# A change to a kernel

A Trainium2 kernel in raw Bass. Each change is traced through the code before it is run; then its result is given, and at the end why.

## The inputs

From the reference program:

~~~python
kernel_name = 'mk_vit_tower_d4_tok_img768_r4_b3973d'
~~~

The reference program's inputs, by name, type and shape:

~~~text
x: float32 [16, 3, 96, 96]
L0_tok_W: float32 [192, 768]
L0_tok_b: float32 [192]
L0_tok_pos: float32 [1, 36, 192]
L0_attn_W_attn: float32 [192, 576]
L0_attn_b_attn: float32 [576]
L0_attn_W_proj: float32 [192, 192]
L0_attn_b_proj: float32 [192]
L0_ffn_router_w: float32 [192, 8]
L0_ffn_router_b: float32 [8]
L0_ffn_w1: float32 [8, 192, 512]
L0_ffn_w2: float32 [8, 192, 512]
L0_ffn_w3: float32 [8, 512, 192]
L1_attn_qkv_w: float32 [576, 192]
L1_attn_proj_w: float32 [192, 192]
L1_attn_proj_b: float32 [192]
L1_ffn_qkv_w: float32 [192, 2304]
L1_ffn_qkv_b: float32 [2304]
L1_ffn_q_norm_w: float32 [64]
L1_ffn_q_norm_b: float32 [64]
L1_ffn_k_norm_w: float32 [64]
L1_ffn_k_norm_b: float32 [64]
L1_ffn_wg_w: float32 [192, 10]
L1_ffn_wg0_w: float32 [192, 2]
L1_ffn_wg1_w: float32 [192, 2]
L1_ffn_proj_w: float32 [768, 192]
L1_ffn_proj_b: float32 [192]
L2_attn_gamma: float32 [192]
L2_attn_beta: float32 [192]
L2_attn_w_qkv: float32 [192, 2304]
L2_attn_w_out: float32 [768, 192]
L2_attn_b_out: float32 [192]
L2_ffn_w_router: float32 [8, 192]
L2_ffn_expert_bias: float32 [8]
L2_ffn_Wg: float32 [8, 384, 192]
L2_ffn_Wu: float32 [8, 384, 192]
L2_ffn_Wd: float32 [8, 192, 384]
L2_ffn_sg: float32 [384, 192]
L2_ffn_su: float32 [384, 192]
L2_ffn_sd: float32 [192, 384]
L3_attn_Wq: float32 [192, 192]
L3_attn_bq: float32 [192]
L3_attn_Wk: float32 [192, 192]
L3_attn_bk: float32 [192]
L3_attn_Wv: float32 [192, 192]
L3_attn_bv: float32 [192]
L3_attn_Wo: float32 [192, 192]
L3_attn_bo: float32 [192]
L3_ffn_router_w: float32 [16, 192]
L3_ffn_w1: float32 [192, 3072]
L3_ffn_w2: float32 [3072, 192]
~~~

## The kernel

This version passes the check below. Parts that the changes do not touch are left out, as marked.

~~~python
from contextlib import ExitStack
import numpy as np
import concourse.bass as bass
from concourse import mybir
ALU = mybir.AluOpType
ACT = mybir.ActivationFunctionType
F32 = mybir.dt.float32
BF16 = mybir.dt.bfloat16
X = mybir.AxisListType.X
B, N, C = 16, 36, 192
NC_ = 2
CR = (128, C - 128)
CB = (CR[0], CR[1] + 1)
TP = 96
NG = B * N // TP
TAU = 3
HB = 8
HN = HB * N
NB = N // TAU
TOKF = 768 // 128
# ... lines 21 to 23 left out
class Attn:
    def __init__(self, name, heads_of_group, dim, slot, stride, token_major, rope=False, qk_norm=False,
# ... lines 26 to 32 left out
        self.mask, self.gated, self.double_ln = mask, gated, double_ln
# ... lines 34 to 37 left out
        self.units = 2 * self.ng
        self.paired = dim == 16 and not token_major
        self.lag = 1 if token_major else 0
        self.first_out = max(self.ng + self.lag + 4, self.units + 1 if token_major else 0)
    def unit(self, u):
        return u % self.ng, u // self.ng
class Moe:
# ... lines 45 to 51 stand in the diff
    def unit(self, u):
        return u // self.per, u // self.chunks % 2, u % self.chunks
    def expert(self, u):
        s, _, ch = self.unit(u)
        return self.owner[s * self.chunks + ch]
    def weighted(self, u):
        return self.expert(u) < self.experts
    def at(self, i):
        n = i - (self.units - 2 * self.per)
        if n < 0:
            return i
        half, slot, ch = n // (2 * self.chunks), n // self.chunks % 2, n % self.chunks
        return self.units - 2 * self.per + slot * self.per + half * self.chunks + ch
    def place(self, u):
        return next(i for i in range(self.units) if self.at(i) == u)
    def half_end(self, j):
        return self.units - (1 - j) * 2 * self.chunks
    def run(self, i):
        return sum(self.starts_run(v) for v in range(i + 1)) - 1
    def starts_run(self, i):
        u, before = self.at(i), self.at(i - 1) if i else 0
        return i == 0 or (self.expert(u), self.unit(u)[1]) != (self.expert(before), self.unit(before)[1])
A0 = Attn("l0a", 3, 16, 32, N, True, rope=True, mask="causal")
A1 = Attn("l1f", 2, 64, 64, N, True, qk_norm=True, gated=True)
A2 = Attn("l2a", 2, 64, 64, N, False, double_ln=True)
# ... lines 77 to 83 stand in the diff
A0.then, A1.then, A2.then, A3.then = M0, None, M2, M3
UNIT0 = {a.name: sum(x.units for x in ATTNS[:i]) for i, a in enumerate(ATTNS)}
TM0 = {A0.name: 0, A1.name: A0.units}
V0 = {a.name: sum(2 * x.vpieces for x in ATTNS[:i]) for i, a in enumerate(ATTNS)}
MU0 = {m.name: sum(x.units for x in MOES[:i]) for i, m in enumerate(MOES)}
MS0 = {m.name: sum(x.slots for x in MOES[:i]) for i, m in enumerate(MOES)}
SG0 = {M0.name: 0, M2.name: M0.units}
AM0 = {m.name: sum(x.weighted(u) for x in MOES[:i] for u in range(x.units)) for i, m in enumerate(MOES)}
SLOTS = [(m, s) for m in MOES for s in range(m.slots)]
RING = 2
PARTS = 9
WG_ = 1024
GRP = 14
STAGES = [("attn", A0), ("moe", M0), ("grid", None), ("attn", A1), ("attn", A2), ("moe", M2), ("attn", A3), ("moe", M3)]
XT0_N = [2 * sum(1 for k, a in STAGES[:i] if k != "attn" or a.tm) for i in range(len(STAGES))]
# ... lines 99 to 104 stand in the diff
def pieces(a, i):
    n = 4 if a.tm else 3
    return range(a.vpieces * (i - 1) // n, a.vpieces * i // n) if 1 <= i <= n else ()
def second_half(stage, a):
    return {A0: 3, A1: 4, A2: 6, A3: 3}[a]
# ... lines 110 to 117 left out
    return sum(SLOTS[i][0].per for i in range(n + 1))
# ... lines 119 to 123 left out
def bass_vit_tower(nc, t, out):
    with ExitStack() as ctx:
        def sb(name, shape, dt=F32):
            return ctx.enter_context(nc.sbuf_tensor(name, shape, dt))
        def sem(name):
            return ctx.enter_context(nc.semaphore(name))
        PS = ctx.enter_context(nc.psum_tensor("PS", [128, 8, 512], F32))
# ... lines 131 to 134 left out
        def Y(g):
            return PS[0:TP, (2, 2, 3, 0, 0, 1)[g], (g % TAU % 2) * C:(g % TAU % 2 + 1) * C]
        H = sb("H", [TP, NG, C])
        XN = sb("XN", [TP, NG, 256])
        XT = sb("XT", [128, NC_, B * N])
        ACC = sb("ACC", [128, NG, C])
        BIG = sb("BIG", [128, TOKF * B * N])
        OT = sb("OT", [128, 6 * B * N])
# ... lines 143 to 151 left out
        nhalf = sb("nhalf", [128, 16])
# ... lines 153 to 178 left out
        rl = sb("rl", [128, 4, 16 * 16])
# ... lines 180 to 182 left out
        maxp = sb("maxp", [TP, NG])
        top8 = sb("top8", [TP, NG, 8])
# ... lines 185 to 192 left out
        with ExitStack() as place:
            def sb1(name, shape, dt=F32):
                return place.enter_context(nc.sbuf_tensor(name, shape, dt))
            QB = [sb1(f"QB{r}", [128, HB, 128]) for r in range(2)]
            KS = [sb1(f"KS{r}", [128, HN]) for r in range(2)]
            VS = sb1("VS", [128, HB, 768])
            ES = [sb1(f"ES{r}", [128, HN]) for r in range(2)]
            PN = [sb1(f"PN{r}", [128, HB, VW]) for r in range(2)]
# ... lines 201 to 207 stand in the diff
            return af(m, m.at(m.half_end(j) - 1 - part))
        def weight(m, e, j):
            if m is M2:
                flat = wqkv["l1f"][:, :, :].rearrange("p c f -> p (c f)")
            elif e < 6:
                flat = BIG
# ... lines 214 to 227 left out
        S = {n: sem(n) for n in (
            "in_first", "in_const", "gu_in0", "gu_in1", "dn_in0", "dn_in1", "out_written", "h_out",
            "centred", "patch_summed", "pads",
            "ln_stats", "ln_rstd", "ln_normed", "ln_turned", "xt0_ready", "xt1_ready", "xv0_ready", "xv1_ready",
# ... lines 232 to 238 stand in the diff
            "comb_made", "ct_ready", "ct_sb", "cb_ready", "cb_sb0", "cb_sb1", "f_sb", "ysum_ready",
            "grid_ready", "grid_sb", "grid_product", "grid_s", "grid_e", "grid_o", "grid_turned", "grid_osb",
# ... lines 241 to 252 left out
        def xt_copy(copy, c, j, grid):
            k, cols = CR[c], slice(HN * j, HN * (j + 1))
# ... lines 255 to 263 left out
        def turned(j, c, lo, hi):
            return PS[lo:hi, 4 + 2 * j + c, 0:HN]
# ... lines 266 to 282 left out
        def _(sp):
            for k in range(TOKF):
                sp.dma_start(WTOK[:, k, :], t["wtok"][:, k, :]).then_inc(in_patch[k], 16)
                sp.dma_start(BIG[:, k * B * N:(k + 1) * B * N], t["patch"][:, k, :]).then_inc(in_patch[k], 16)
            def qkv(a):
                for c in range(NC_):
                    sp.dma_start(wqkv[a.name][0:CB[c], c, :], t[f"wqkv_{a.name}_{c}"]).then_inc(in_att[a.name], 16)
# ... lines 290 to 336 left out
            for j in range(2):
                sp.wait_ge(S["h_out"], j + 1)
                sp.dma_start(out.rearrange("b n f -> (b n) f").rearrange("(j p t) f -> j p (t f)", j=2, t=TAU)[j],
                             H[:, TAU * j:TAU * (j + 1), :].rearrange("p t f -> p (t f)")).then_inc(S["out_written"], 16)
            sp.wait_ge(S["out_written"], 32)
        @block.tensor
        def _(pe):
            mm, tr = nc.tensor.matmul, nc.tensor.transpose
            def turn(k, j):
                moe = STAGES[k][0] == "moe"
                for tau in range(TAU):
                    if tau == 0:
                        pe.wait_ge(S["ln_normed"], 2 * k + j + 1)
                    for c in range(NC_):
                        x = XN[:, TAU * j + tau, c * 128:c * 128 + CR[c]]
                        last = tr(PS[0:CR[c], 4 + 2 * j + c, tau * TP:(tau + 1) * TP], x, cst[0:TP, 0:TP])
                        if moe and c:
                            last = mm(PS[64:128, 5 + 2 * j, tau * TP:(tau + 1) * TP], x, cst[0:TP, 0:TP],
                                      start=True, stop=True)
                last.then_inc(S["ln_turned"], 1)
            def wait_xt(k, j):
                pe.wait_ge(S["xt0_ready"], XT0_N[k] + j + 1)
                pe.wait_ge(S["xt1_ready"], 2 * k + j + 1)
            def wait_xv(a, j):
                pe.wait_ge(S["xv0_ready"], 2 * XV_N[a.name] + j + 1)
# ... lines 362 to 370 stand in the diff
            def moe(m, stage):
                u0, mi = MU0[m.name], MOES.index(m)
                def hidden(u):
                    s, j, ch = m.unit(u)
                    U, r, cols = u0 + u, s % RING, slice(HN * j, HN * (j + 1))
                    if ch == 0 and j == 0:
                        pe.wait_ge(S["gu_lo"], 2 * (slot_index(m, s) + 1))
# ... lines 378 to 385 stand in the diff
                        o = PS[:, 2 * k + u % 2, 0:HN]
                        w = slice((k * m.chunks + ch) * 128, (k * m.chunks + ch + 1) * 128)
                        mm(o, WH[r][:, 0, w], XH[:, cols], start=True, stop=False)
                        mm(o, WH[r][:, 0, w], XL[:, cols], start=False, stop=False)
                        mm(o, WL[r][:, 0, w], XH[:, cols], start=False, stop=False)
                        mm(o, WH[r][:, 1, w], X1[:, cols], start=False, stop=False)
                        last = mm(o, WL[r][:, 1, w], X1[:, cols], start=False, stop=True)
# ... lines 393 to 400 left out
                def spread(e, j, bank):
                    mm(PS[:, bank, 0:HN], picks(m, e), CT[:, HN * j:HN * (j + 1)],
                       start=True, stop=True).then_inc(S["cb_ready"], 1)
                def spread_both(e):
                    if e == 0:
                        pe.wait_ge(S["ct_sb"], mi + 1)
                    for j in range(2):
                        if e >= 1:
                            pe.wait_ge(cb_sb[j], 8 * mi + e)
                        spread(e, j, 6 + j)
# ... lines 411 to 417 left out
                def down(i):
# ... lines 419 to 421 left out
                    pe.wait_ge(S["ah_lo"], I + 1)
# ... lines 423 to 433 left out
                    mm(FB(j, 0), W[:, 0:128], lo, start=False, stop=final)
                    mm(FB(j, 1), both, lo, start=False, stop=final).then_inc(S["w3_done"], 1)
                def by_tokens(j):
                    f1, f2 = summed(m, j, 0), summed(m, j, 1)
                    pe.wait_ge(S["f_sb"], 4 * mi + 2 * j + 2)
                    for tau in range(TAU):
                        bank, o = 4 + 2 * j + tau // 2, tau % 2 * C
                        rows = slice(tau * TP, (tau + 1) * TP)
# ... lines 442 to 457 stand in the diff
                        down(u - m.lag)
                    if u - m.lag == m.half_end(0) + 2:
                        by_tokens(0)
                if stage + 1 < len(STAGES):
                    turn(stage + 1, 0)
                by_tokens(1)
            def attention(a, stage):
                u0 = UNIT0[a.name]
                W, P2 = wqkv[a.name], wp[a.name]
                def gate_logits():
# ... lines 468 to 472 left out
                    last.then_inc(S["logits"], 1)
                def token_major(u):
# ... lines 475 to 480 left out
                    if g == 0:
                        wait_xt(stage, j)
# ... lines 483 to 489 left out
                def qk(u):
                    g, j = a.unit(u)
                    U = u0 + u
                    if a.tm:
                        pe.wait_ge(S["tm_done"], TM0[a.name] + u + 1)
                    if a.gated and u == 0:
                        pe.wait_ge(S["r_shift"], 2)
# ... lines 497 to 530 left out
                def scores(u):
                    U = u0 + u
# ... lines 533 to 547 left out
                def turn_probs(u):
                    U = u0 + u
# ... lines 550 to 556 left out
                def mix(u):
                    U = u0 + u
# ... lines 559 to 583 left out
                for i in range(a.units + lag + 4):
# ... lines 585 to 603 left out
                    if i == a.first_out:
                        pe.wait_ge(S["o_sb"], u0 + a.ng)
# ... lines 606 to 611 left out
                    if late == 2:
                        pe.wait_ge(S["o_sb"], u0 + a.units - 2)
# ... lines 614 to 616 left out
                pe.wait_ge(S["s_taken"], u0 + a.units)
                turn(stage + 1, 0)
                pe.wait_ge(S["o_sb"], u0 + a.units)
                output(range(TAU, NG), range(a.ng - 2, a.ng)).then_inc(S["y_ready"], 1)
            def grid_attention(stage):
                pe.wait_ge(in_att["grid"], 48)
                for i in range(NG):
# ... lines 624 to 626 left out
                    if ks == 0:
                        wait_xt(stage, j)
# ... lines 629 to 635 left out
                pe.wait_ge(S["grid_sb"], NG)
# ... lines 637 to 669 left out
        def _(act):
            activation = nc.scalar.activation
            def evac_xt(k, kind, a, j):
# ... lines 673 to 676 left out
                act.wait_ge(S["ln_turned"], 2 * k + j + 1)
                if kind != "attn" or a.tm:
                    xt_copy(copy, 0, j, kind == "grid").then_inc(S["xt0_ready"], 1)
                if kind == "attn":
                    copy(xv_half(0, j, 128).rearrange("k b (m t) -> k t b m", t=TAU),
                         PS[:, 4 + 2 * j, 0:HN].rearrange("k (t b m) -> k t b m", t=TAU, b=HB)).then_inc(S["xv0_ready"], 1)
            def evac_split(k, m, j):
                def copy(o, i):
                    return activation(o, i, ACT.Copy)
                mi, cols = MOES.index(m), slice(HN * j, HN * (j + 1))
                act.wait_ge(S["ln_turned"], 2 * k + j + 1)
                if j == 0:
                    copy(XT[:, 0, cols], turned(j, 0, 0, 128)).then_inc(S["xt0_ready"], 1)
                copy(XT[0:64, 1, cols], turned(j, 1, 0, 64)).then_inc(S["xt1_ready"], 1)
                if j == 1:
                    act.wait_ge(S["xt0_ready"], XT0_N[k] + 2)
                copy(XH[:, cols], turned(j, 0, 0, 128)).then_inc(S["x_high"], 1)
                copy(X1[:, cols], turned(j, 1, 0, 128)).then_inc(S["x1_high"], 1)
            def up_high(m, s, part):
# ... lines 696 to 700 left out
                activation(WH[r][:, part, 0:m.width], RG[r][:, part, 0:m.width], ACT.Copy).then_inc(S["gu_hi"], 1)
            def down_high(m, s):
# ... lines 703 to 706 left out
                activation(DW[r][:, 0:m.chunks, 0:C], RD[r][:, 0:m.chunks * C].rearrange("p (k f) -> p k f", f=C),
                           ACT.Copy).then_inc(S["dn_hi"], 1)
            def moe(m, k):
                u0, mi = MU0[m.name], MOES.index(m)
                def gate(u):
                    U = u0 + u
                    act.wait_ge(S["g_ready"], U + 1)
                    if m.up:
                        if SG0[m.name] + u >= 2:
# ... lines 716 to 723 stand in the diff
                    if m.weighted(u):
                        act.wait_ge(S["am_ready"], mixed(m, i))
                    else:
                        act.wait_ge(S["a_ready"], u0 + u + 1)
                    if I >= PARTS:
                        act.wait_ge(S["w3_done"], I - PARTS + 1)
                    activation(AH[I % PARTS][:, :], af(m, u), ACT.Copy).then_inc(S["ah_hi"], 1)
                def weights_turned():
                    act.wait_ge(S["ct_ready"], mi + 1)
                    e2 = 2 * m.experts
                    activation(CT[0:e2, :].rearrange("p (j n) -> p j n", j=2), PS[0:e2, 4:7:2, 0:HN],
                               ACT.Copy).then_inc(S["ct_sb"], 1)
# ... lines 736 to 754 stand in the diff
                    if u >= m.lag and v == 1 and s < m.slots:
                        down_high(m, s)
                for j in range(2):
# ... lines 758 to 763 stand in the diff
            def attention(a, stage):
                u0 = UNIT0[a.name]
                def keys(u):
                    U = u0 + u
# ... lines 768 to 770 left out
                    if a.tm:
                        o = KS[u % 2][0:a.fq, :].rearrange("f (p t) -> f t p", t=TAU)
                        i = PS[0:a.fq, 1, 0:HN].rearrange("f (t p) -> f t p", t=TAU)
                    else:
                        o, i = KS[u % 2][0:a.fq, :], PS[0:a.fq, 1, 0:HN]
                    if a.paired:
                        if u == 0:
                            act.wait_ge(S["pads"], PADDED.index(a) + 1)
                        for r in range(2):
                            rows = slice(VW * r, VW * r + a.fq)
                            last = activation(KS[u % 2][rows, :].rearrange("f (i r n) -> f i r n", r=2, n=N)[:, :, r],
                                              PS[rows, 1, 0:HN // 2].rearrange("f (i n) -> f i n", n=N), ACT.Copy)
                        last.then_inc(S["k_sb"], 1)
                        for h in range(a.hg):
                            last = activation(QB[u % 2][rows, 0:HB // 2, h * N:(h + 1) * N],
                                              PS[rows, 0, 0:HN // 2].rearrange("f (i n) -> f i n", n=N), ACT.Copy,
                                              scale=mh[rows, h:h + 1])
                        last.then_inc(S["q1_sb"], 1)
                    elif a.qk_norm:
                        activation(o, i, ACT.Identity, bias=qn[:, 3:4], scale=qn[:, 2:3]).then_inc(S["k_sb"], 1)
                    else:
                        activation(o, i, ACT.Copy).then_inc(S["k_sb"], 1)
                def queries(u):
                    U = u0 + u
                    if u == 0:
                        act.wait_ge(S["pads"], PADDED.index(a) + 1)
# ... lines 797 to 805 left out
                def vals(j, p):
                    act.wait_ge(S["v_ready"], V0[a.name] + j * a.vpieces + p + 1)
                    o = 384 * (p % a.vparts)
                    activation(VS[:, 4 * j + p // a.vparts, o:o + 384], PS[:, 4 + 2 * j + p % 2, 0:384],
                               ACT.Copy).then_inc(S["v_sb"], 1)
                def exps(u):
                    U = u0 + u
# ... lines 813 to 815 left out
                def probs_turned(u):
                    U = u0 + u
# ... lines 818 to 820 left out
                    view = lambda x: x.rearrange("p (i r) -> p i r", i=4)[:, :, 0:a.rows]
                    activation(view(PT[u % 2][:, :]), view(PS[:, 4, :]), ACT.Copy).then_inc(S["pt_sb"], 1)
                def outs(u):
                    U = u0 + u
# ... lines 825 to 827 left out
                    activation(OT[0:a.fv, o:o + HN].rearrange("f (i r n) -> f r i n", i=4, r=2),
                               OB[0:a.fv, :, :].rearrange("f r (i n) -> f r i n", i=4), ACT.Copy).then_inc(S["o_sb"], 1)
                def square(u):
# ... lines 831 to 835 left out
                    act.wait_ge(S["qk_ready"], u0 + u - 1)
                    activation(TX[u % 2][:, :], PSF[0:TP, 1024:1024 + TAU * 256], ACT.Copy).then_inc(S["tm_taken"], 1)
                lag = 1 if a.tm else 0
                for i in range(a.units + lag + 4):
# ... lines 840 to 861 left out
                        up_high(a.then, 0, i - 4)
                    if a.then and i == 6:
                        down_high(a.then, 0)
                    if a is A0 and i == 7:
                        activation(selr[:, :], sel[:, 0:24], ACT.Copy)
            def grid_attention(stage):
                for i in range(0, NG):
                    if i == 3:
                        evac_xt(stage, "grid", None, 1)
                    act.wait_ge(S["grid_ready"], i + 1)
                    activation(GQ[:, i * 576:(i + 1) * 576].rearrange("p (n w) -> p n w", n=2),
                               PS[0:TP, 2 * (i % 2):2 * (i % 2) + 2, 0:288], ACT.Copy).then_inc(S["grid_sb"], 1)
                for j in range(2):
                    act.wait_ge(S["grid_s"], j + 1)
                    e = sg1[:, 1, 0:108]
                    activation(e, e, ACT.Exp, scale=0.25).then_inc(S["grid_e"], 1)
                for g in range(NG):
                    act.wait_ge(S["grid_turned"], g + 1)
                    activation(GT[:, 3 * g * TP:3 * (g + 1) * TP], PS[0:64, 4 + g % 2, 0:3 * TP],
                               ACT.Copy).then_inc(S["grid_osb"], 1)
# ... lines 882 to 884 left out
            for i, (kind, arg) in enumerate(STAGES):
                if kind == "moe":
                    moe(arg, i)
                    continue
                y += 1
                evac_xt(i, kind, arg, 0)
                if kind == "attn":
                    act.wait_ge(S["in_const"], 16 * (len(consts) - FIRST))
                    attention(arg, i)
                    continue
                grid_attention(i)
        @block.vector
        def _(dve):
            V = nc.vector
            count = [0]
            def link(ins):
                count[0] += 1
                ins.then_inc(S["dve_step"], 1)
                dve.wait_ge(S["dve_step"], count[0])
            def statistics(n, src, j):
# ... lines 905 to 911 left out
                V.tensor_scalar(var[:, TAU * j:TAU * (j + 1)], mv[:, TAU * j:TAU * (j + 1), 1], EPS, None,
                                ALU.add).then_inc(S["ln_stats"], 1)
# ... lines 914 to 919 left out
            def evac_xt(k, kind, a, j):
# ... lines 921 to 924 left out
                dve.wait_ge(S["ln_turned"], 2 * k + j + 1)
                xt_copy(copy, 1, j, kind == "grid").then_inc(S["xt1_ready"], 1)
                if kind == "attn":
                    dve.wait_ge(S["xt1_ready"], 2 * k + j + 1)
                    V.tensor_copy(xv_half(1, j, CB[1]), XT[0:CB[1], 1, HN * j:HN * (j + 1)].rearrange("k (b n) -> k b n", b=HB)
                                  ).then_inc(S["xv1_ready"], 1)
            def layer_norm(k, j):
# ... lines 932 to 937 stand in the diff
                    link(normalised(n, H, j))
# ... lines 939 to 946 stand in the diff
                if kind != "moe":
                    evac_xt(k, kind, a, 0)
                layer_norm(k, 1)
                if kind != "moe":
                    evac_xt(k, kind, a, 1)
# ... lines 952 to 963 left out
            def split_x(m, j):
                mi, cols = MOES.index(m), slice(HN * j, HN * (j + 1))
                dve.wait_ge(S["x_high"], 2 * mi + j + 1)
                V.tensor_tensor(XL[:, cols], turned(j, 0, 0, 128), XH[:, cols].bitcast(F32),
                                ALU.subtract).then_inc(S["x_split"], 1)
                dve.wait_ge(S["x1_high"], 2 * mi + j + 1)
                V.tensor_tensor(X1[64:128, cols], turned(j, 1, 64, 128), X1[64:128, cols].bitcast(F32),
                                ALU.subtract).then_inc(S["x1_low"], 1)
            def softmax(rows, w, parts, logits, add=None):
                G = w[0]
                view = lambda k, o, n: rl[0:rows, k, 0:G * w[1]].rearrange("p (g e) -> p g e", g=G)[:, :, o:o + n]
# ... lines 975 to 979 left out
            def normalise(rows, w, parts, view, r):
                dve.wait_ge(S["r_exp"], r + 1)
                G = w[0]
                for n_, (o, n) in enumerate(parts):
                    link(V.tensor_reduce(rs[0:rows, n_, 0:G], view(1, o, n), X, ALU.add))
                    link(V.reciprocal(rs[0:rows, n_, 0:G], rs[0:rows, n_, 0:G]))
                    link(V.tensor_tensor(view(2, o, n), view(1, o, n),
                                         rs[0:rows, n_, 0:G].unsqueeze(2).to_broadcast([rows, G, n]), ALU.mult))
            def top_mask(dst, sel, rows, G, E, k):
# ... lines 989 to 991 left out
                other = sel.unsqueeze(2).to_broadcast(cube)
                own = sel.unsqueeze(3).to_broadcast(cube)
                V.tensor_tensor(r1, other, own, ALU.is_gt)
                link(V.tensor_tensor(r2, other, own, ALU.is_equal))
                link(V.tensor_tensor(r2, r2, tri[0:rows, 0:E, 0:E].unsqueeze(1).to_broadcast(cube), ALU.mult))
                link(V.tensor_tensor(r1, r1, r2, ALU.add))
                link(V.tensor_reduce(dst, r1, X, ALU.add))
                link(V.tensor_scalar(dst, dst, float(k), None, ALU.is_lt))
# ... lines 1000 to 1014 stand in the diff
                for g in range(NG):
# ... lines 1016 to 1025 stand in the diff
                    last = V.match_replace(mask[:, g, :], top8[:, g, :], chosen[:, g, :], -2.0e38)
                link(last)
                if m is M0:
                    V.tensor_scalar(CB2[:, :, 0:m.experts], mask, -1.0e38, None, ALU.is_lt).then_inc(S["comb_made"], 1)
                else:
                    link(V.tensor_scalar(mask, mask, -1.0e38, None, ALU.is_lt))
            def router_weights(m, view):
                e = m.experts
                probs, c = view(2, 0, e), view(3, 0, e)
# ... lines 1035 to 1043 left out
            def centre(n):
# ... lines 1045 to 1049 left out
                m = cw[0:CB[c], 4 * n:4 * (n + 1)]
                link(V.tensor_reduce(m, w, X, ALU.add))
                link(V.tensor_scalar(m, m, -1.0 / 64, None, ALU.mult))
                last = V.tensor_tensor(w, w, m.unsqueeze(2).to_broadcast([CB[c], 4, 64]), ALU.add)
                if n == NC_ * A1.ng - 1:
                    last.then_inc(S["centred"], 1)
            def moe(m, k):
                u0, mi = MU0[m.name], MOES.index(m)
# ... lines 1058 to 1065 stand in the diff
                    dve.wait_ge(S["a_ready"], u0 + u + 1)
                    dve.wait_ge(S["cb_ready"], 16 * mi + m.run(i) + 1)
                    V.tensor_tensor(af(m, u), af(m, u), PS[:, 2 + m.run(i) % 2, 0:HN], ALU.mult).then_inc(S["am_ready"], 1)
                def low(i):
                    u, I = m.at(i), u0 + i
                    dve.wait_ge(S["ah_hi"], I + 1)
                    V.tensor_tensor(AL[I % PARTS][:, :], af(m, u), AH[I % PARTS][:, :].bitcast(F32),
                                    ALU.subtract).then_inc(S["ah_lo"], 1)
# ... lines 1074 to 1095 stand in the diff
                        low(u - m.lag + 1)
                    s, v = u // m.per, u % m.per
                    if s + 1 < m.slots and v in (1, 3):
# ... lines 1099 to 1104 left out
            def stream(k, j):
                kind, a = STAGES[k - 1] if k else ("patch", None)
# ... lines 1107 to 1114 left out
                elif kind == "moe":
                    dve.wait_ge(S["ysum_ready"], 2 * MOES.index(a) + j + 1)
# ... lines 1117 to 1124 left out
                    else:
# ... lines 1126 to 1128 left out
                        if a is M3:
# ... lines 1130 to 1132 left out
                else:
                    dve.wait_ge(S["y_ready"], 2 * y + j + 1)
                    dve.wait_ge(S["bias_added"], y + 1)
# ... lines 1136 to 1142 stand in the diff
                parts = [(0, 10), (10, 2), (12, 2)]
                last, view = softmax(128, (HB, GRP), parts, logits)
                last.then_inc(S["r_shift"], 1)
                normalise(128, (HB, GRP), parts, view, 1)
                p, m10 = view(2, 0, 10), view(3, 0, 10)
                top_mask(m10, p, 128, HB, 10, 2)
                link(V.tensor_tensor(m10, m10, p, ALU.mult))
# ... lines 1150 to 1163 left out
            def attention(a, stage):
                u0 = UNIT0[a.name]
                def token_major(u):
# ... lines 1167 to 1170 left out
                    if a.rope:
                        if u >= 2:
                            dve.wait_ge(S["qk_ready"], u0 + u - 1)
# ... lines 1174 to 1179 left out
                        V.tensor_tensor(tx, tx, t2, ALU.add).then_inc(S["tm_done"], 1)
                    else:
                        dve.wait_ge(S["tm_rstd"], u + 1)
                        dve.wait_ge(S["tm_taken"], u + 1)
                        V.tensor_tensor(tx.rearrange("p (h d) -> p h d", d=64), tx.rearrange("p (h d) -> p h d", d=64),
                                        ssq[:, 2, :].unsqueeze(2).to_broadcast([TP, 12, 64]),
                                        ALU.mult).then_inc(S["tm_done"], 1)
                def mean_square(u):
                    dve.wait_ge(S["tm_square"], u + 1)
                    link(V.tensor_reduce(ssq[:, 0, :], T2[:, :].rearrange("p (h d) -> p h d", d=64), X, ALU.add))
                    V.tensor_scalar(ssq[:, 1, :], ssq[:, 0, :], 1.0 / 64, EPS, ALU.mult, ALU.add).then_inc(S["tm_sum"], 1)
                def queries(u):
                    U = u0 + u
                    dve.wait_ge(S["qk_ready"], U + 1)
                    if u == 0 and a in PADDED:
                        dve.wait_ge(S["pads"], PADDED.index(a) + 1)
                    if U >= 2:
                        dve.wait_ge(S["s_ready"], U - 1)
                    for h in range(a.hg if a.paired else 0):
                        last = V.tensor_scalar(QB[u % 2][0:a.fq, 0:HB // 2, h * N:(h + 1) * N],
                                               PS[0:a.fq, 0, 0:HN // 2].rearrange("f (i n) -> f i n", n=N),
                                               mh[0:a.fq, h:h + 1], None, ALU.mult)
                    for h in range(0 if a.paired else a.hg):
                        o, i = q_views(a, u, h)
                        last = V.tensor_scalar(o, i, mh[0:a.fq, 3 + h:4 + h], None, ALU.mult)
                    last.then_inc(S["q_sb"], 1)
                def shift(u):
                    U = u0 + u
# ... lines 1208 to 1220 left out
                def norm(u):
                    U = u0 + u
# ... lines 1223 to 1233 left out
                    if u == 0 and a in PADDED:
                        dve.wait_ge(S["pads"], PADDED.index(a) + 1)
                    if U >= 2:
                        dve.wait_ge(S["pt_ready"], U - 1)
                    V.tensor_tensor(PN[u % 2][0:a.rows, :, 0:N], e, inv.unsqueeze(2).to_broadcast([a.rows, HB, N]),
                                    ALU.mult).then_inc(S["p_sb"], 1)
# ... lines 1240 to 1320 left out
        def _(pool):
            G = nc.gpsimd
            count = [0]
            def link(ins):
                count[0] += 1
                ins.then_inc(S["pool_step"], 1)
                pool.wait_ge(S["pool_step"], count[0])
            G.memset(nhalf[:, :], -0.5)
            link(G.memset(tri[:, :, :], 1.0))
            link(G.affine_select(out=tri[:, :, :], in_=tri[:, :, :], compare_op=ALU.is_gt, fill=0.0, base=0,
                                 pattern=[[1, 16], [-1, 16]], channel_multiplier=0))
            def pads(a):
                for r in range(2):
                    last = G.memset(PN[r][:, :, N:], 0.0)
                    if a.paired:
                        G.memset(QB[r][:, :, :], 0.0)
                        last = G.memset(KS[r][:, :], 0.0)
                last.then_inc(S["pads"], 1)
            y = n = 0
            for i, (kind, arg) in enumerate(STAGES):
                double, moe = kind == "attn" and arg.double_ln, kind == "moe"
                if arg is A0 or arg is A1:
                    pads(arg)
                for j in range(2):
                    for second in range(2 if double else 1):
                        pool.wait_ge(S["ln_stats"], n + 1)
                        r = rstd[:, TAU * j:TAU * (j + 1)]
                        G.tensor_tensor(r, var[:, TAU * j:TAU * (j + 1)], nhalf[0:TP, 0:TAU], ALU.pow).then_inc(S["ln_rstd"], 1)
# ... lines 1349 to 1353 left out
                if kind != "moe":
                    pool.wait_ge(S["ln_normed"], 2 * i + 2)
                    G.tensor_tensor(H[:, :, :], H[:, :, :], bias[:, 1 + y, :].unsqueeze(1).to_broadcast([TP, NG, C]),
                                    ALU.add).then_inc(S["bias_added"], 1)
                    y += 1
                    if kind == "grid":
                        pool.wait_ge(S["grid_sb"], NG)
                        prod, q, k = grid_product(1)
                        G.tensor_tensor(prod.rearrange("p (q k f) -> p q k f", q=3, k=3), q, k,
                                        ALU.mult).then_inc(S["grid_product"], 1)
                elif arg.up:
                    mi, u0 = MOES.index(arg), MU0[arg.name]
                    for n_ in range(arg.units):
# ... lines 1367 to 1370 left out
                        pool.wait_ge(S["a_ready"], u0 + u + 1)
                        pool.wait_ge(cb_sb[j], 8 * mi + e + 1)
                        G.tensor_tensor(af(arg, u), af(arg, u), weight(arg, e, j), ALU.mult).then_inc(S["am_ready"], 1)
                if kind == "attn" and arg.qk_norm:
                    for u in range(arg.units):
                        pool.wait_ge(S["tm_sum"], u + 1)
                        G.tensor_tensor(ssq[:, 2, :], ssq[:, 1, :], nhalf[0:TP, 0:12], ALU.pow).then_inc(S["tm_rstd"], 1)
def layouts(a):
# ... lines 1379 to 1390 left out
    def attn(at, wq, wk, wv, wo, bq, bk, bv):
# ... lines 1392 to 1419 left out
    def moe(m, gate, up, down):
# ... lines 1421 to 1477 left out
~~~

## The check

Each version is built for the chip and then run in the instruction-level simulator with its race detector on. The run must end, and the outputs must be finite and agree with the reference within bounds. A version can fail by a data race, a semaphore race, a deadlock, NaN or inf, wrong values, a read of memory that it has not written, or a refusal by the build. The simulator fills memory that was never written with NaN and refuses most reads of bytes that still belong to an earlier tile. The race detector takes semaphore waits and drains, with what follows from them, as order. Queue order serves between TensorE's matmuls and transposes, except in the row-tile case below; on another engine it does not order a compute instruction's write after an earlier compute instruction's read, whatever the distance. It also counts as data races, when nothing orders them, two engines on one PSUM bank and 32-partition quadrant, reads included; two matmuls from different row tiles of one tiling mode into one bank and quadrant; and two Pool instructions in which different Q7 cores both read or both write the same 16 partitions, the cores being counted from each operand's start partition. A wait on an engine's compute instruction covers its earlier compute instructions. Most reads of SBUF or PSUM bytes last written under another tensor's name are refused, padding included.

## Change 1, to the kernel above

~~~diff
--- before.py
+++ after.py
@@ -45,7 +45,9 @@
     def __init__(self, name, slots, chunks, up, act, experts, topk, owner, lag):
         self.name, self.slots, self.chunks, self.up, self.act = name, slots, chunks, up, act
         self.experts, self.topk, self.owner, self.lag = experts, topk, owner, lag
-        self.gated = 4 if up else 6
+        self.gated = {"l0f": 7, "l2f": 8, "l3f": 14}[name]
+        self.rings = 1 if name == "l0f" else 2
+        self.second = 2 if up else 3
         self.per = chunks * 2
         self.units = slots * self.per
         self.width = chunks * 128 * (2 if up else 1)
@@ -77,7 +79,7 @@
 A3 = Attn("l3a", 3, 16, 32, N, False, mask="band")
 ATTNS = [A0, A1, A2, A3]
 M0 = Moe("l0f", 8, 4, True, ACT.Silu, 8, 1, [s for s in range(8) for _ in range(4)], 12)
-M2 = Moe("l2f", 9, 3, True, ACT.Silu, 8, 2, [e for e in [8, *range(8)] for _ in range(3)], 12)
+M2 = Moe("l2f", 9, 3, True, ACT.Silu, 8, 2, [e for e in [8, *range(8)] for _ in range(3)], 14)
 M3 = Moe("l3f", 6, 4, False, ACT.Gelu_apprx_tanh, 16, 8,
          list(range(8)) + [8 + e for e in range(8) for _ in range(2)], 20)
 MOES = [M0, M2, M3]
@@ -99,6 +101,7 @@
 PADDED = [A0, A1, A3]
 ROUTER = {"l0f": (0, 8), "l2f": (2, 8), "l3f": (3, 16)}
 LN0 = [2 * i + 2 * sum(1 for k, a in STAGES[:i] if k == "attn" and a.double_ln) for i in range(len(STAGES))]
+TAKEN = [2 * sum(1 for k, _ in STAGES[:i] if k == "attn") for i in range(len(STAGES) + 1)]
 YN = [sum(1 for k, _ in STAGES[:i] if k != "moe") for i in range(len(STAGES) + 1)]
 XV_N = {"l0a": 0, "l1f": 1, "l2a": 2, "l3a": 3}
 CONSTS = ["ident", "posb", "bias0", "mh", "rope", "masks", "bias", "gb", "qn", "ebias", "wr0", "wr1", "wr2", "wr3", "sel"]
@@ -201,7 +204,7 @@
             PT = [sb1(f"PT{r}", [128, 512]) for r in range(2)]
             TX = [sb1(f"TX{r}", [TP, TAU * 256]) for r in range(2)]
         def af(m, u):
-            rings = (OT, BIG)[0:1 if m.up else 2]
+            rings = (OT, BIG)[0:m.rings]
             k = u % (12 * len(rings))
             return rings[k // 12][:, k % 12 * HN:(k % 12 + 1) * HN]
         def summed(m, j, part):
@@ -232,7 +235,7 @@
             "x_high", "x1_high", "x1_low", "x_split",
             "tm_ready", "tm_square", "tm_taken", "tm_sum", "tm_rstd", "tm_done", "qk_ready", "q_sb", "q1_sb", "k_sb", "v_ready", "v_sb",
             "s_ready", "s_taken", "e_ready", "p_sb", "pt_ready", "pt_sb", "o_ready", "o_sb", "y_ready",
-            "bias_added",
+            "bias_added", "y_taken",
             "logits", "gates_made", "gates_in", "r_shift", "r_exp",
             "g_ready", "sg_ready", "a_ready", "am_ready", "ah_hi", "ah_lo", "w3_done",
             "gu_hi", "gu_lo", "dn_hi", "dn_lo",
@@ -362,9 +365,11 @@
                 pe.wait_ge(S["xv1_ready"], 2 * XV_N[a.name] + j + 1)
             def router(i, e, stage, j):
                 wait_xt(stage, j)
+                if j == 0:
+                    pe.wait_ge(S["x_split"], 2 * MOES.index(STAGES[stage][1]) + 1)
                 for g in range(TAU * j, TAU * (j + 1)):
                     for c in range(NC_):
-                        last = mm(PS[0:TP, 3, g * e:(g + 1) * e], XT[0:CB[c], c, g * TP:(g + 1) * TP],
+                        last = mm(PS[0:TP, 4, g * e:(g + 1) * e], XT[0:CB[c], c, g * TP:(g + 1) * TP],
                                   wr[i][0:CB[c], c, :], start=(c == 0), stop=(c == NC_ - 1))
                 if j == 1:
                     last.then_inc(S["logits"], 1)
@@ -378,8 +383,8 @@
                     if s == 0 and ch == 0:
                         pe.wait_ge(S["x_split"], 2 * mi + j + 1)
                         pe.wait_ge(S["x1_low"], 2 * mi + j + 1)
-                    if u == 1:
-                        pe.wait_ge(S["r_shift"], ROUTER[m.name][0] + 1)
+                    if u == 0:
+                        pe.wait_ge(S["y_taken"], TAKEN[stage])
                     if U >= 2:
                         pe.wait_ge(S["a_ready"], U - 1)
                     for k in range(2 if m.up else 1):
@@ -442,16 +447,18 @@
                         tr(PS[0:TP, bank, o:o + 128], f1[:, rows], cst[:, :])
                         last = mm(PS[0:TP, bank, o + 128:o + C], f2[:, rows], sel[:, 24:], start=True, stop=True)
                     last.then_inc(S["ysum_ready"], 1)
-                router(*ROUTER[m.name], stage, 0)
-                turn(stage, 1)
-                router(*ROUTER[m.name], stage, 1)
                 for u in range(m.units + m.lag):
                     if u < m.units:
                         hidden(u)
+                    if u == 1:
+                        router(*ROUTER[m.name], stage, 0)
+                        turn(stage, 1)
+                    if u == m.second:
+                        router(*ROUTER[m.name], stage, 1)
                     if u == m.gated:
                         turn_weights()
-                    if m.up and 2 <= u - m.gated < 10:
-                        spread_both(u - m.gated - 2)
+                    if m.up and 1 <= u - m.gated < 9:
+                        spread_both(u - m.gated - 1)
                     if not m.up and 0 <= u - m.lag + 4 < m.units and m.starts_run(u - m.lag + 4):
                         spread_run(u - m.lag + 4)
                     if u >= m.lag:
@@ -716,8 +723,8 @@
                             act.wait_ge(S["a_ready"], U - 1)
                         activation(SG[u % 2][:, :], PS[:, u % 2, 0:HN], m.act).then_inc(S["sg_ready"], 1)
                     else:
-                        if u >= 24:
-                            act.wait_ge(S["ah_lo"], u0 + m.place(u - 24) + 1)
+                        if u >= 12 * m.rings:
+                            act.wait_ge(S["ah_lo"], u0 + m.place(u - 12 * m.rings) + 1)
                         activation(af(m, u), PS[:, u % 2, 0:HN], m.act).then_inc(S["a_ready"], 1)
                 def high(i):
                     u, I = m.at(i), u0 + i
@@ -736,19 +743,23 @@
                 def spread(e):
                     act.wait_ge(S["cb_ready"], 16 * mi + 2 * e + 1)
                     activation(weight(m, e, 0), PS[:, 6, 0:HN], ACT.Copy).then_inc(cb_sb[0], 1)
-                for j in range(2):
-                    evac_split(k, m, j)
-                router_exp(ROUTER[m.name][0], NG * m.experts, TP)
+                evac_split(k, m, 0)
                 for u in range(m.units + m.lag):
                     if u < m.units:
                         gate(u)
+                    if u == 1:
+                        evac_split(k, m, 1)
+                    if u == 3 and m is not M0:
+                        router_tanh(ROUTER[m.name][0], NG * m.experts)
+                    if u == m.units and m is M0:
+                        router_exp(ROUTER[m.name][0], NG * m.experts, TP)
                     s, v = u // m.per, u % m.per
                     if s + 1 < m.slots and v in (0, 2):
                         up_high(m, s + 1, v // 2)
                     if u == m.gated:
                         weights_turned()
-                    if m.up and 2 <= u - m.gated < 10:
-                        spread(u - m.gated - 2)
+                    if m.up and 1 <= u - m.gated < 9:
+                        spread(u - m.gated - 1)
                     if 0 <= u - m.lag + 2 < m.units:
                         high(u - m.lag + 2)
                     s, v = (u - m.lag) // m.per + 1, (u - m.lag) % m.per
@@ -758,6 +769,9 @@
                     act.wait_ge(S["w3_done"], u0 + m.half_end(j))
                     for part in range(2):
                         activation(summed(m, j, part), FB(j, part), ACT.Copy).then_inc(S["f_sb"], 1)
+            def router_tanh(i, w):
+                act.wait_ge(S["r_shift"], i + 1)
+                activation(rl[0:TP, 1, 0:w], rl[0:TP, 0, 0:w], ACT.Tanh, scale=1.0 / 16).then_inc(S["r_exp"], 1)
             def router_exp(i, w, rows):
                 act.wait_ge(S["r_shift"], i + 1)
                 activation(rl[0:rows, 1, 0:w], rl[0:rows, 0, 0:w], ACT.Exp).then_inc(S["r_exp"], 1)
@@ -932,6 +946,8 @@
                 kind, a = STAGES[k]
                 double = kind == "attn" and a.double_ln
                 n = LN0[k] + (2 if double else 1) * j
+                if j == 1 and kind == "moe":
+                    split_x(a, 0)
                 stream(k, j)
                 if double:
                     statistics(n, H, j)
@@ -939,8 +955,6 @@
                     n += 1
                 src = XN if double else H
                 statistics(n, src, j)
-                if j == 1 and kind == "moe":
-                    split_x(a, 0)
                 normalised(n, src, j).then_inc(S["ln_normed"], 1)
             def second_half_in(k):
                 kind, a = STAGES[k]
@@ -1000,15 +1014,26 @@
             def router_shift(m):
                 r, e = ROUTER[m.name]
                 dve.wait_ge(S["logits"], r + 1)
-                logits = PS[0:TP, 3, 0:NG * e].rearrange("p (g e) -> p g e", g=NG)
+                logits = PS[0:TP, 4, 0:NG * e].rearrange("p (g e) -> p g e", g=NG)
                 last, view = softmax(TP, (NG, e), [(0, e)], logits)
                 last.then_inc(S["r_shift"], 1)
                 return view
+            def powers_of_e(view, r, e):
+                dve.wait_ge(S["r_exp"], r + 1)
+                x = view(1, 0, e)
+                link(V.tensor_scalar(x, x, -1.0, 1.0, ALU.mult, ALU.add))
+                link(V.reciprocal(x, x))
+                link(V.tensor_scalar(x, x, 2.0, -1.0, ALU.mult, ALU.add))
+                for _ in range(3):
+                    link(V.tensor_tensor(x, x, x, ALU.mult))
             def router_probs(m, view):
                 r, e = ROUTER[m.name]
-                normalise(TP, (NG, e), [(0, e)], view, r)
-                probs = view(2, 0, e)
-                chosen = probs
+                if m is M0:
+                    chosen = view(0, 0, e)
+                else:
+                    powers_of_e(view, r, e)
+                    normalise(TP, (NG, e), [(0, e)], view, r)
+                    probs = chosen = view(2, 0, e)
                 if m is M2:
                     chosen = view(0, 0, e)
                     link(V.tensor_tensor(chosen, probs, ebias[:, :].unsqueeze(1).to_broadcast([TP, NG, e]), ALU.add))
@@ -1016,10 +1041,13 @@
                     last = V.max(top8[:, g, :], chosen[:, g, :])
                 link(last)
                 if m.topk < 8:
-                    if m is M0:
-                        V.tensor_copy(maxp[:, :], top8[:, :, 0])
                     link(V.memset(top8[:, :, m.topk:], -3.0e38))
                 return chosen
+            def largest(m, view):
+                r, e = ROUTER[m.name]
+                dve.wait_ge(S["r_exp"], r + 1)
+                link(V.tensor_reduce(maxp[:, :], view(1, 0, e), X, ALU.add))
+                link(V.reciprocal(maxp[:, :], maxp[:, :]))
             def router_mask(m, view, chosen):
                 mask = view(3, 0, m.experts)
                 for g in range(NG):
@@ -1058,8 +1086,8 @@
                 def product(u):
                     U = u0 + u
                     dve.wait_ge(S["sg_ready"], SG0[m.name] + u + 1)
-                    if u >= 12:
-                        dve.wait_ge(S["ah_lo"], u0 + m.place(u - 12) + 1)
+                    if u >= 12 * m.rings:
+                        dve.wait_ge(S["ah_lo"], u0 + m.place(u - 12 * m.rings) + 1)
                     V.tensor_tensor(af(m, u), SG[u % 2][:, :], PS[:, 2 + u % 2, 0:HN], ALU.mult).then_inc(S["a_ready"], 1)
                 def weigh(i):
                     u = m.at(i)
@@ -1074,22 +1102,27 @@
                 def spread(e):
                     dve.wait_ge(S["cb_ready"], 16 * mi + 2 * e + 2)
                     V.tensor_copy(weight(m, e, 1), PS[:, 7, 0:HN]).then_inc(cb_sb[1], 1)
-                cols = slice(HN, 2 * HN)
-                dve.wait_ge(S["ln_turned"], 2 * k + 2)
-                V.tensor_copy(XT[:, 0, cols], turned(1, 0, 0, 128)).then_inc(S["xt0_ready"], 1)
-                split_x(m, 1)
-                view = router_shift(m)
+                def second_half_split():
+                    dve.wait_ge(S["ln_turned"], 2 * k + 2)
+                    V.tensor_copy(XT[:, 0, HN:], turned(1, 0, 0, 128)).then_inc(S["xt0_ready"], 1)
+                    split_x(m, 1)
                 for u in range(m.units + m.lag):
-                    if u == 0:
-                        chosen = router_probs(m, view)
                     if m.up and u < m.units:
                         product(u)
-                    if u == 0:
+                    if u == 1:
+                        second_half_split()
+                    if u == 3:
+                        view = router_shift(m)
+                    if u == 4:
+                        chosen = router_probs(m, view)
+                    if u == 5:
                         router_mask(m, view, chosen)
-                    if u == 1 and m is not M0:
+                    if u == 6 and m is not M0:
                         router_weights(m, view)
-                    if m.up and 2 <= u - m.gated < 10:
-                        spread(u - m.gated - 2)
+                    if u == m.units + 4 and m is M0:
+                        largest(m, view)
+                    if m.up and 1 <= u - m.gated < 9:
+                        spread(u - m.gated - 1)
                     if not m.up and 0 <= u - m.lag + 3 < m.units:
                         weigh(u - m.lag + 3)
                     if 0 <= u - m.lag + 1 < m.units:
@@ -1136,7 +1169,12 @@
                     g = TAU * j
                     flat = H[:, g:g + 2, :].rearrange("p g f -> p (g f)")
                     V.tensor_tensor(flat, PS[0:TP, 2 - 2 * j, 0:2 * C], flat, ALU.add)
-                    link(V.tensor_tensor(H[:, g + 2, :], Y(g + 2), H[:, g + 2, :], ALU.add))
+                    last = V.tensor_tensor(H[:, g + 2, :], Y(g + 2), H[:, g + 2, :], ALU.add)
+                    if kind == "attn":
+                        last.then_inc(S["y_taken"], 1)
+                        dve.wait_ge(S["y_taken"], TAKEN[k - 1] + j + 1)
+                    else:
+                        link(last)
             def gates(a):
                 dve.wait_ge(S["logits"], 2)
                 logits = PS[:, 0, 0:HB * GRP].rearrange("p (g e) -> p g e", g=HB)
~~~

### Trace

1. Hunks, in order.
- Moe fields: `gated` becomes 7/8/14, `rings` 1/2/2, `second` 2/2/3. M2 `lag` goes 12→14.
- `TAKEN` and semaphore `y_taken` are new; `af` takes `m.rings`, so M2 now uses OT and BIG.
- PE `router`: logits move from bank 3 to bank 4, with a wait on `x_split`.
- PE `hidden`: the `r_shift` wait at u=1 goes and a `y_taken` wait at u=0 comes. `router` and `turn(stage, 1)` move inside the loop, and `spread_both` starts at gated+1.
- ACT: `evac_split(k, m, 1)` moves to u=1, `router_tanh` runs at u=3 for M2/M3, `router_exp` at u=64 for M0.
- DVE: `split_x(a, 0)` precedes `stream`. `router_shift`, `router_probs` and `router_mask` run at u=3, 4, 5. `powers_of_e` and `largest` are new, and `maxp` is now 1/sum of exps.
- DVE `stream`: `y_taken` replaces `link` after an attention stage.

2. Is the `y_taken` count right? TAKEN is 0,2,2,2,4,6,6,8,8. Stage 1 adds 1,2; stage 4 waits TAKEN[3]+1,+2 = 3,4; stage 5 waits 5,6; stage 7 waits 7,8. PE waits 2, 6 and 8 for M0, M2 and M3, each the total by then. The DVE wait on its own increment also covers the preceding `flat` add. Banks 0 to 3, which held Y, are free when `hidden(0)` writes banks 0 and 2.

3. Can the new start deadlock? PE runs hidden(0), hidden(1), router half 0, `turn(stage, 1)`. The turn needs `ln_normed` 2k+2. DVE gives that after `split_x(a, 0)`, which needs `x_high` and `x1_high` from ACT's first `evac_split`, ahead of its loop. ACT at u=1 does gate(1), then waits `ln_turned` 2k+2. DVE at u=1 (after product(1) for M0 and M2) copies XT half 1 and raises `xt0_ready`; ACT then makes XH, and DVE splits.
PE hidden(2) needs `a_ready` U-1, that is product(0) or gate(0), already issued. The second router at u=2 (u=3 for M3) then finds `xt0_ready` and `xt1_ready`. For M2, hidden(3) is the first j=1 unit and its `x_split` comes from DVE u=1. No cycle.

4. Is bank 4 free for logits? Its readers are the ACT copies to XT and XH, then DVE's XL subtraction. `pe.wait_ge(S["x_split"], 2 * MOES.index(STAGES[stage][1]) + 1)` follows all of them. At j=1, ACT reads bank 7 while DVE copies bank 6, and ACT reads bank 6 only after `xt0_ready` XT0_N+2. This part is ordered.

5. Is the tanh form right? With t = tanh(x/16), the steps give 1-t, its reciprocal, then 2/(1-t)-1 = (1+t)/(1-t) = e^(x/8). Three squarings give e^x. `powers_of_e` waits `r_exp`, so rl row 1 is written. `largest` gives 1/sum, the top probability, since the shifted maximum is 0. It runs at u=68, inside M0's 76 trips, and `router_exp` at u=64 feeds it. The values agree.

6. Who orders M0's first read of the shifted logits? Softmax ends in a DVE instruction whose only mark is `last.then_inc(S["r_shift"], 1)`; it is not linked. Formerly `normalise` began with `dve.wait_ge(S["r_exp"], r + 1)`. ACT raised that after waiting on `r_shift`, so DVE's own write was known to be complete. For M0 the new branch is only `chosen = view(0, 0, e)`, and then `last = V.max(top8[:, g, :], chosen[:, g, :])` reads rl row 0. Neither `powers_of_e` nor `normalise` runs there.

7. Does some wait between u=3 and u=4 cover it? Product(4) waits `sg_ready` 5, that is gate(4), which needs `g_ready` 5 and `a_ready` 3. PE's hidden(4) needs `a_ready` 3, `x_split` 2 and `x1_low` 2. All of these are DVE work from product(2) or the u=1 split, before softmax at u=3. `ah_lo` is not waited below u=12.
The v=3 weight split at u=3 has its lines left out. The printed ACT side raises `gu_hi` from a path with no M0 `r_shift` wait, since `router_exp` is at u=64. Nothing printed waits on softmax's last instruction or on a later DVE one. This is a DVE read after a DVE write ordered by the queue alone. The Trainium skill's VectorE page says its DRAIN does not make a same-engine read-after-write safe. It also says one intervening op removed the stale read on silicon, but a queue neighbour is not a semaphore order. This stays open as a race.

8. Is bank 6 free when `down` first reaches half 1? By the banks of `by_tokens`, FB(1, .) appears to be banks 6 and 7; its definition is left out. For M0, spread(7) is at u=15 and down(4) at u=16. `down` waits `ah_lo` 5: low(4) at DVE u=15, after DVE's spread(7), so bank 7 is covered. low(4) waits `ah_hi` 5: high(4) at ACT u=14, before ACT's spread(7) reads `PS[:, 6, 0:HN]` at u=15. hidden(16) needs product(14), hence gate(14), and an older `gu_lo` count.
For M2, spread(7) is at u=16, high(3) at u=15 and down(3) at u=17: the same gap. Before the change spread(7) was at u=13, with high(4) at u=14 for M0 and high(3) at u=13 for M2, after the spread in that trip; both were covered. Part of `down` is left out and could hold a `cb_sb` wait, so this is a second, conditional race.

9. Remaining places. M2's ring of 24: u=24 waits on the place of unit 0, and low(0) runs at u=13. BIG holds 3456 columns, 12 slots of 288. M2's weights lie in `wqkv["l1f"]`, not BIG. M3's `gated` of 14 precedes its first `spread_run` at u=16. `maxp` is linked after its reciprocal.

10. Weighing. Arithmetic, counts and liveness close. M0's `V.max` has lost the `r_exp` wait that ordered it after softmax, on every schedule, and it comes first in the run. The bank 6 read by ACT against `down` is a second candidate for the same class. The doubt is whether left-out lines supply an order, or whether the detector accepts the distance on one engine. The forecast is a data race.

Verdict before the run: it fails with a data race (chance of passing: 27 in 100).

### Result

The version failed with a data race.

~~~text
RaceCondition: Single-core race (core 0)
READ(rl) without proper synchronization with prior op WRITE(rl) which is DVE instruction #160, but this READ is only synchronized with DVE instructions through #159.
Prior Instruction I-8009 : DVE TensorTensor wait:S[dve_step]>=55 out=[dt.float32@rl_set:[[1024, 96], [1, 48]]] in=[dt.float32@PS_set+2048:[[4096, 96], [1, 48]], dt.float32@rs_set:[[128, 96], [1, 6], [0, 8]]] op=AluOpType.subtract  update:S[r_shift]++1
Current Instruction I-8014 : DVE Max out=[dt.float32@top8_set:[[48, 96], [1, 8]]] in=[dt.float32@rl_set:[[1024, 96], [1, 8]]] 
~~~

## Trying a fix

Steps 6 and 7 found it: the `subtract` is DVE #160, marked only by `r_shift`; the `Max` is synchronized through #159. M0's branch needs a wait on that mark. Step 8's likely bank 6 gap gets a `cb_sb` wait on PE.

~~~diff
--- before.py
+++ after.py
@@ -458,4 +458,7 @@
                     if u == m.gated:
                         turn_weights()
+                    if m.up and u == m.gated + 9:
+                        for j in range(2):
+                            pe.wait_ge(cb_sb[j], 8 * mi + 8)
                     if m.up and 1 <= u - m.gated < 9:
                         spread_both(u - m.gated - 1)
@@ -1030,4 +1033,5 @@
                 r, e = ROUTER[m.name]
                 if m is M0:
+                    dve.wait_ge(S["r_shift"], r + 1)
                     chosen = view(0, 0, e)
                 else:
~~~

`r_shift` reaches 1 only when M0's subtract completes, so `V.max` is ordered. The PE wait asks for 8 or 16 evacuations, all fed by `spread_both(7)` one trip earlier, and precedes `down(4)` for M0 and `down(3)` for M2. Neither wait closes a cycle in the printed lines. The remaining risk is a fault in left-out lines or later stages that the early stop hid. Chance of passing: 77 in 100.

The patched version passed the check.

The run confirms that the two waits together pass, though the patched version was not run on a chip. The `r_shift` wait cures the reported race and gives up nothing of the change. The `cb_sb` wait guesses at left-out `FB` and `down` lines. The try's phrase "all fed by `spread_both(7)`" is too broad: only the last evacuation on each semaphore comes from `spread_both(7)`, and the others come from earlier spreads. No run tested this wait alone, so it may be surplus order: it holds PE before `down(4)` (M0) or `down(3)` (M2) until both evacuations of `spread(7)` are done.

## Why change 1 failed

By the check, semaphore waits and drains count as order, and queue order serves between TensorE's matmuls and transposes, except in the row-tile case, but not between these two DVE instructions. Before the change, `normalise` waited `r_exp`, which ACT raised after its own `r_shift` wait, and M0's `V.max` then read `view(2, 0, e)`, which `normalise` had written with a linked multiply. The change skips `normalise` for M0 and points `V.max` at `view(0, 0, e)`, the output of the unlinked subtract, with no wait on `r_shift` or `r_exp` in between.

On the chip, the Trainium skill's VectorE page measures stale same-engine reads between consecutive DVE ops and says one intervening op removes them. `product(4)` stands between, so harm is unlikely, without a guarantee.

The trace in hindsight. The forecast was right. Step 6 decided it, and step 7 closed the possible rescues: `product(4)` needs `sg_ready` 5, `gate(4)` needs `a_ready` 3, and the DVE work behind them is all older than the subtract. The result settles two doubts: the left-out weight split at u=3 gives no cover, and distance on one engine does not count.

Step 8's second race, ACT's `spread(7)` reading bank 6 against `down`, rested on left-out `FB` and parts of `down`. The failing run reported only the first race, and the patched version carried a wait for the second as well, so neither run shows whether it was real. Its trip numbers recount correctly: `spread(7)` at u=15 and `down(4)` at u=16 for M0, and `spread(7)` at u=16 and `down(3)` at u=17 for M2.

To carry over. When a change drops a round trip through another engine, or points a read at a different buffer, check what orders each same-engine read after the write it depends on. On an engine other than TensorE, this check needs a semaphore wait or a drain for that order, or something that follows from one.
